# Deeper pipelining of the projection phase (z = x·U): one transpose bank and buffer per step, later z copies

A Trainium2 kernel in raw Bass, reviewed for correctness before it was run.

## The reference

~~~python
import numpy as np
import jax
import jax.numpy as jnp
def _softmax(x, axis=-1):
    return jax.nn.softmax(x, axis=axis)
def _gelu(x):
    return jax.nn.gelu(x, approximate=True)
def _silu(x):
    return jax.nn.silu(x)
def _sigmoid(x):
    return jax.nn.sigmoid(x)
def _layernorm(x, axis=-1, eps=1e-05):
    m = jnp.mean(x, axis=axis, keepdims=True)
    v = jnp.var(x, axis=axis, keepdims=True)
    return (x - m) / jnp.sqrt(v + eps)
def _scatter_add(tgt, idx, src, axis=0):
    return tgt.at[idx].add(src)
def _segment_sum(src, seg, n):
    return jax.ops.segment_sum(src, seg, n)
kernel_name = 'mk_gnn_resnorm_d1_gnn_r64_62be96'
def setup_inputs(seed: int=0):
    np.random.seed(seed)
    _w = jnp.asarray
    def _rec_inputs():
        import jax
        import jax.numpy as jnp
        _gk = jax.random.key(seed)
        x = -0.0002117 + 1 * jax.random.normal(jax.random.fold_in(_gk, 1), (100000, 256), jnp.float32)
        _s = jax.random.randint(jax.random.fold_in(_gk, 2), (12500,), 0, 100000, jnp.int32)
        _d = jax.random.randint(jax.random.fold_in(_gk, 3), (12500,), 0, 100000, jnp.int32)
        _loop = jnp.arange(100000, dtype=jnp.int32)
        src = jnp.concatenate([_s, _d, _loop])
        dst = jnp.concatenate([_d, _s, _loop])
        _o = jnp.argsort(dst, stable=True)
        src = src[_o]
        dst = dst[_o]
        return (x, src, dst)
    x, src, dst = _rec_inputs()
    def _L0_gnn_setup():
        import jax, jax.numpy as jnp
        import numpy as np
        N, D_DIM, K, R = (100000, 256, 4, 16)
        E_RAND = 25000
        ETA, LAM, C = (0.5, 0.1, 0.5)
        key = jax.random.key(seed)
        k1, k2, k3, k4 = jax.random.split(key, 4)
        Z = jax.random.normal(k1, (N, D_DIM), jnp.float32)
        U = jax.random.normal(k2, (K, D_DIM, R), jnp.float32) / np.float32(np.sqrt(D_DIM))
        Dmat = jax.random.normal(k3, (D_DIM, D_DIM), jnp.float32) / np.float32(np.sqrt(D_DIM))
        head_w = jnp.ones((K,), jnp.float32) / K
        rnd = jax.random.randint(k4, (2, E_RAND), 0, N)
        loops = jnp.stack([jnp.arange(N), jnp.arange(N)])
        edge_index = jnp.concatenate([rnd, loops], axis=1)
        return {'Z': Z, 'U': U, 'Dmat': Dmat, 'head_w': head_w, 'edge_index': edge_index}
    _L0_gnn_all = _L0_gnn_setup()
    _L0_gnn_in = {k: v for k, v in _L0_gnn_all.items() if k in ('U', 'Dmat', 'head_w')}
    del _L0_gnn_all
    return {'x': x, 'src': src, 'dst': dst, 'L0_gnn_U': _L0_gnn_in['U'], 'L0_gnn_Dmat': _L0_gnn_in['Dmat'], 'L0_gnn_head_w': _L0_gnn_in['head_w']}
def reference(x, src, dst, L0_gnn_U, L0_gnn_Dmat, L0_gnn_head_w):
    import jax
    import jax.numpy as jnp
    def _L0_gnn_ref(Z, U, Dmat, head_w, edge_index):
        import jax, jax.numpy as jnp
        import numpy as np
        N, D_DIM, K, R = (100000, 256, 4, 16)
        E_RAND = 25000
        ETA, LAM, C = (0.5, 0.1, 0.5)
        src, dst = (edge_index[0], edge_index[1])
        scale = np.float32(np.sqrt(R))
        ZU = jnp.einsum('nd,kdr->knr', Z, U)
        zs = ZU[:, src, :]
        zd = ZU[:, dst, :]
        logits = (zs * zd).sum(-1) / scale
        seg_max = jax.vmap(lambda l: jax.ops.segment_max(l, dst, num_segments=N))(logits)
        exp_l = jnp.exp(logits - seg_max[:, dst])
        seg_sum = jax.vmap(lambda e: jax.ops.segment_sum(e, dst, num_segments=N))(exp_l)
        alpha = exp_l / (seg_sum[:, dst] + 1e-16)
        weighted = alpha[..., None] * zs
        agg = jax.vmap(lambda w_: jax.ops.segment_sum(w_, dst, num_segments=N))(weighted)
        w = jax.nn.softmax(head_w)
        ssa = jnp.einsum('k,knr,kdr->nd', w, agg, U)
        Z_half = (1.0 - C) * Z + C * ssa
        DZ = Z_half @ Dmat.T
        residual = Z_half - DZ @ Dmat
        grad_step = Z_half + ETA * (residual @ Dmat)
        return jax.nn.relu(grad_step - ETA * LAM)
    edge_index = jnp.stack([src, dst])
    x = _layernorm(x + _L0_gnn_ref(x, L0_gnn_U, L0_gnn_Dmat, L0_gnn_head_w, edge_index), axis=-1)
    return x
_drawn_inputs = setup_inputs
def setup_inputs(seed=0):
    import zlib
    import numpy as np
    out = dict(_drawn_inputs(seed))
    spreads = {'L0_gnn_head_w': (0.25, 0.2)}
    factors = {}
    for name, (base, spread) in spreads.items():
        noise = np.random.default_rng([zlib.crc32(name.encode()), seed]).standard_normal(out[name].shape)
        drawn = base * np.exp(spread * noise) if base else spread * noise
        out[name] = jnp.asarray(drawn.astype(out[name].dtype))
    for name, factor in factors.items():
        out[name] = (out[name] * factor).astype(out[name].dtype)
    return out
~~~

## The kernel before

This version passed the check below.

Parts that the change does not touch are left out, as marked.

~~~python
import concourse.bass as bass
from concourse import mybir
from contextlib import ExitStack
N, D, K, R, E = 100000, 256, 4, 16, 125000
F = K * R
P = 128
HALVES = D // P
ETA, LAM, C = 0.5, 0.1, 0.5
EPS_SUM, EPS_LN = 1e-16, 1e-5
BIG = 1.0e38
BN = 1024
BT = BN // P
HB = BN // 2
HT = BT // 2
NBLOCKS = -(-N // BN)
LAST_BASE = N - BN
SLOTS = 4
BTURNS = NBLOCKS // SLOTS
ET = 125
TG = 25
GE = ET * TG
GROUPS = E // GE
GPAIRS = GROUPS // 2
TILES = GROUPS * TG
WIN = P
CT = 5
CHUNKS = TG // CT
KJ = K * TG
GB = GE // BN
TB = 2 * GB
XB = 3
PLAIN = 5
assert all(GE * (g - 1) - (E - N) >= BN * GB * (g - 2 * PLAIN + 1) for g in range(2 * PLAIN, GROUPS))
CTURNS = GPAIRS - PLAIN
HP = P // K
STEPS = BT // 2
IQ = 8
ROW = -(-TG // 4) * 4
SPR = TG + 1
def build(nc, x, src, dst, U, Dmat, head_w, out):
    f32, i32 = mybir.dt.float32, mybir.dt.int32
    ALU, ACT, AX = mybir.AluOpType, mybir.ActivationFunctionType, mybir.AxisListType
    ctx = ExitStack()
    with ctx:
        def sb(name, shape, dt=f32):
            return ctx.enter_context(nc.sbuf_tensor(name, shape, dt))
        def sem(name):
            return ctx.enter_context(nc.semaphore(name))
        def sem4(name):
            return [sem(f"{name}{p}") for p in range(SLOTS)]
        def sem2(name):
            return [sem(f"{name}{p}") for p in range(2)]
        ps = [ctx.enter_context(nc.psum_tensor(f"bank{b}", [P, 512], f32)) for b in range(8)]
        z_dram = nc.dram_tensor("z_dram", [N + WIN, F], f32).ap()
        num_dram = nc.dram_tensor("num_dram", [F, N + GE], f32).ap()
        den_dram = nc.dram_tensor("den_dram", [K, N + GE], f32).ap()
        rden_dram = nc.dram_tensor("rden_dram", [K, N], f32).ap()
        dst_pad = nc.dram_tensor("dst_pad", [1, E + 2], i32).ap()
        ident = sb("ident", [P, P])
        iota_i = sb("iota_i", [P, P + 1], i32)
        iota_row = sb("iota_row", [P, P])
        iota_col = sb("iota_col", [P, 1])
        ones = sb("ones", [1, P])
        minus1 = sb("minus1", [1, 1], i32)
        U_sb = sb("U_sb", [P, HALVES, F])
        Mh = sb("Mh", [P, HALVES, D])
        G2 = sb("G2", [P, D])
        hw = sb("hw", [P, K])
        hwm = sb("hwm", [P, 1])
        hws = sb("hws", [P, 1])
        src_col = sb("src_col", [ET, TILES], i32)
        node_col = sb("node_col", [P, TILES])
        dst_rel = sb("dst_rel", [ET, TILES])
        first_i = sb("first_i", [1, GROUPS, ROW], i32)
        off_i = sb("off_i", [1, GROUPS, ROW], i32)
        gap_i = sb("gap_i", [1, GROUPS], i32)
        xs = [sb(f"xs{s}", [P, 2, HT, D]) for s in range(XB)]
        xT = [sb(f"xT{p}", [P, 2, HALVES, P]) for p in range(2)]
        zo = [sb(f"zo{s}", [P, 2, HT, F]) for s in range(SLOTS)]
        idx_g = [sb(f"idx_g{p}", [ET, TG], i32) for p in range(2)]
        zs = [sb(f"zs{p}", [ET, TG, F]) for p in range(2)]
        zw = [sb(f"zw{p}", [WIN, TG, F]) for p in range(2)]
        dst_b = sb("dst_b", [P, TG, ET], i32)
        rows_i = [sb(f"rows_i{p}", [KJ, ET + 2], i32) for p in range(2)]
        nodes_g = sb("nodes_g", [P, TG])
        rel_g = sb("rel_g", [ET, TG])
        spread = [sb(f"spread{p}", [WIN, CT, ET]) for p in range(2)]
        onehot = sb("onehot", [P, TG, WIN])
        prod = sb("prod", [ET, CT, K, R])
        logit = sb("logit", [ET, K, TG])
        rows = sb("rows", [KJ, ET + 2])
        pen = sb("pen", [KJ, ET + 1])
        pen_first = sb("pen_first", [KJ, ET])
        pen_last = sb("pen_last", [KJ, ET])
        fmax = sb("fmax", [KJ, ET])
        rmax = sb("rmax", [KJ, ET])
        m1 = sb("m1", [KJ, ET])
        m2 = sb("m2", [KJ, ET])
        shifted = sb("shifted", [KJ, ET])
        edge4 = sb("edge4", [1, 4, KJ])
        differ = sb("differ", [1, 2, KJ])
        fpen = sb("fpen", [1, K, SPR])
        bpen = sb("bpen", [1, K, SPR])
        fval = sb("fval", [1, K, SPR])
        bval = sb("bval", [1, K, SPR])
        run = sb("run", [1, K, SPR])
        back = sb("back", [1, K, SPR])
        besides = sb("besides", [1, 2, KJ])
        rrow = sb("rrow", [1, 2, K, R])
        rrow2 = sb("rrow2", [1, 2, K, R])
        rscale = sb("rscale", [P, 1])
        W = sb("W", [P, TG, 2, F])
        agg = [sb(f"agg{p}", [P, GE + WIN]) for p in range(2)]
        raw_i = onehot[:ET, :, :].rearrange("p t e -> p (t e)")[:, 0:2 * ET * IQ].bitcast(i32).rearrange("p (s c) -> p s c", s=2)
        raw_f = W[:ET, :, :, :].rearrange("p t a f -> p (t a f)")[:, 0:2 * ET * IQ].rearrange("p (s c) -> p s c", s=2)
        def part(buf, start, size):
            return buf[:, :, :].rearrange("p t f -> p (t f)")[:, start:start + size]
        xs.append(part(dst_b, 0, BT * D).bitcast(f32).rearrange("p (h t d) -> p h t d", h=2, t=HT))
        dst_col = part(zs[0], 0, TILES)
        first_all = part(zw[0], 0, TILES)
        D_sb = part(zw[1], 0, HALVES * D).rearrange("p (h d) -> p h d", h=HALVES)
        DtD = part(zw[1], HALVES * D, HALVES * D).rearrange("p (h d) -> p h d", h=HALVES)
        Uw = part(zw[1], 2 * HALVES * D, HALVES * 2 * F).rearrange("p (h a f) -> p h a f", h=HALVES, a=2)
        rden = [sb(f"rden{p}", [P, GB * BN // HP]) for p in range(2)]
        nd = [sb(f"nd{p}", [P, 2, HB]) for p in range(2)]
        aggn = [sb(f"aggn{p}", [P, HT, P]) for p in range(2)]
        AB, LI = P, P + 2 * KJ
        stats = sb("stats", [P, BT, 6])
        mv = [sb(f"mv{p}", [P, BT, 2]) for p in range(2)]
        varm = [sb(f"varm{p}", [P, 2, BT]) for p in range(2)]
        minus_half = sb("minus_half", [P, BT])
        rstd = [sb(f"rstd{p}", [P, BT]) for p in range(2)]
        nmr = [sb(f"nmr{p}", [P, BT]) for p in range(2)]
        const_step = sem("const_step")
        w_in = sem("w_in")
        pad_out = sem("pad_out")
        idx_float = sem("idx_float")
        idx_ps = sem("idx_ps")
        idx_sb = sem("idx_sb")
        prep_pe = sem("prep_pe")
        prep_dve = sem("prep_dve")
        prep_act = sem("prep_act")
        gate = sem("gate")
        x_in = sem4("x_in")
        xt_ps = sem4("xt_ps")
        xt_sb = [sem(f"xt_sb{m}") for m in range(2)]
        xt_used = [sem(f"xt_used{m}") for m in range(2)]
        z_sb = sem2("z_sb")
        z_out = sem4("z_out")
        idx_ready = sem2("idx_ready")
        gathered = [[sem(f"gathered{p}_{c}") for c in range(CHUNKS)] for p in range(2)]
        zw_in = sem2("zw_in")
        rows_in = sem2("rows_in")
        cols_g = sem("cols_g")
        spread_done = sem2("spread_done")
        zd_ps = sem2("zd_ps")
        prod_done = sem2("prod_done")
        logit_done = sem2("logit_done")
        oh_done = sem("oh_done")
        flag_step = sem("flag_step")
        flag_ps = sem("flag_ps")
        lrow_ps = sem("lrow_ps")
        scan_step = sem("scan_step")
        ab_ps = sem("ab_ps")
        chain_step = sem("chain_step")
        li_ps = sem("li_ps")
        r_exp = sem("r_exp")
        r_ps = sem("r_ps")
        shifted_ps = sem("shifted_ps")
        p_done = sem("p_done")
        w_done = sem2("w_done")
        agg_ps = sem("agg_ps")
        agg_step = sem("agg_step")
        flushed = sem2("flushed")
        x2_in = [sem(f"x2_in{s}") for s in range(XB)]
        den_in = sem2("den_in")
        rden_sb = sem2("rden_sb")
        rden_out = sem2("rden_out")
        nd_in = sem2("nd_in")
        quot = sem2("quot")
        xt2_ps = sem2("xt2_ps")
        xt2_sb = [sem(f"xt2_sb{m}") for m in range(2)]
        g_ps = sem2("g_ps")
        h_done = sem2("h_done")
        stat_step = sem2("stat_step")
        norm_step = sem2("norm_step")
        normed = sem2("normed")
        out_done = [sem(f"out_done{s}") for s in range(XB)]
        CONSTS = 14
        W_IN = 16 * 9
        PREP_IDX = 9
        PREP = 21
        FLAG, SCAN, CHAIN, AGG, STAT = 9, 5, 9, 2 + 2 * TG, 2 * BT + 2
        def block_base(b):
            return LAST_BASE if isinstance(b, int) and b == NBLOCKS - 1 else b * BN
        def block_rows(t, base):
            return t[bass.ds(base, BN), :].rearrange("(h p t) d -> p h (t d)", h=2, t=HT)
        def blocks(eng, body):
            def turn(i, slots):
                for s in range(slots):
                    body(i, s, s % 2, i * SLOTS + s, i * (SLOTS // 2) + s // 2)
            turn(0, SLOTS)
            with eng.Fori(1, BTURNS) as i:
                turn(i, SLOTS)
            turn(BTURNS, NBLOCKS - BTURNS * SLOTS)
        def group_pairs(eng, body):
            for par in range(2):
# ... lines 208 to 216 left out
        def last_halves():
            return [(b // TB, b // GB % 2, range(b % TB, b % TB + min(GB, NBLOCKS - b)))
                    for b in range(CTURNS * TB, NBLOCKS, GB)]
        def last_blocks():
            return [(ti, j) for ti, half, js in last_halves() for j in js]
        def den_range(ti, half):
            base, n = (ti * 2 + half) * GB * BN, GB * BN
            if isinstance(ti, int):
                n = min(n, N - base)
            return bass.ds(base, n), n // HP
        def block_of(ti, j):
            return ti * TB + j, j % 2, ti * (TB // 2) + j // 2, j % XB, ti * (TB // XB) + j // XB
        def free(eng, sem_, value):
            if not isinstance(value, int) or value > 0:
                eng.wait_ge(sem_, value)
        def z_stored(eng):
            for s in range(SLOTS):
                eng.wait_ge(z_out[s], 16 * len(range(s, NBLOCKS, SLOTS)))
        def row_values(eng_type, table, g, limit):
            return nc.values_load_multi_w_load_instructions(
# ... lines 237 to 242 left out
        def _(sp):
            for h in range(HALVES):
                sp.dma_start(U_sb[:, h, :].rearrange("p (k r) -> p k r", k=K),
                             U[:, h * P:(h + 1) * P, :].rearrange("k p r -> p k r")).then_inc(w_in, 16)
                sp.dma_start(D_sb[:, h, :], Dmat[h * P:(h + 1) * P, :]).then_inc(w_in, 16)
# ... lines 248 to 257 left out
            def load_x(i, s, par, b, n):
                free(sp, xt_ps[s], 4 * i)
                sp.dma_start(xs[s][:, :, :, :].rearrange("p h t d -> p h (t d)"),
                             block_rows(x, block_base(b))).then_inc(x_in[s], 16)
                if isinstance(b, int) and b < SLOTS:
                    return
                store_z(i - 1, s, par, b - SLOTS, n - SLOTS // 2)
            def store_z(i, s, par, b, n):
                sp.wait_ge(z_sb[par], n + 1)
                if isinstance(b, int) and b == NBLOCKS - 1:
                    sp.wait_ge(z_out[(b - 1) % SLOTS], 16 * ((b - 1) // SLOTS + 1))
                sp.dma_start(z_dram[bass.ds(block_base(b), BN), :].rearrange("(h p t) f -> p h (t f)", h=2, t=HT),
                             zo[s][:, :, :, :].rearrange("p h t f -> p h (t f)")).then_inc(z_out[s], 16)
            blocks(sp, load_x)
            for b in range(NBLOCKS - SLOTS, NBLOCKS):
                store_z(b // SLOTS, b % SLOTS, b % 2, b, b // 2)
            sp.wait_ge(prep_dve, PREP_IDX)
            sp.wait_ge(pad_out, 32)
            sp.wait_ge(w_in, W_IN)
            z_stored(sp)
            def load_group(i, par, g, ti):
                if ti is not None:
                    sp.wait_ge(flushed[par], 32 * i)
                    passed(sp)
# ... lines 282 to 291 left out
                for t, n0 in enumerate(row_values(mybir.EngineType.SP, first_i, g, N - 1)):
                    sp.dma_start(zw[par][:, t, :], z_dram[bass.ds(n0, WIN), :]).then_inc(zw_in[par], 16)
                if ti is not None:
                    store_rden(ti, par)
                    for j in range(GB * par, GB * (par + 1)):
# ... lines 297 to 311 left out
            def load_block(ti, j):
# ... lines 313 to 326 left out
                passed(sp)
                sp.dma_start(xs[s][:, :, :, :].rearrange("p h t d -> p h (t d)"),
                             block_rows(x, base)).then_inc(x2_in[s], 16)
            group_pairs(sp, load_group)
# ... lines 331 to 340 left out
            for s in range(XB):
                sp.wait_ge(out_done[s], 16 * len(range(s, NBLOCKS, XB)))
        @block.gpsimd
        def _(pool):
# ... lines 345 to 362 left out
            def gather(i, par, g, ti):
# ... lines 364 to 369 left out
                for t in range(TG):
                    pool.indirect_dma_start(
                        out=zs[par][:, t, :], out_offset=None, in_=z_dram[:, :],
                        in_offset=bass.IndirectOffsetOnAxis(ap=idx_g[par][:, t:t + 1], axis=0),
                        ).then_inc(gathered[par][t // CT], 16)
                    if t % 8 == 7 and ti is not None:
                        if par == 1:
                            normalise(ti, t // 8)
                        elif not isinstance(ti, int):
                            normalise(ti - 1, GB + t // 8)
            def normalise(ti, j):
                b, par, n, s, ns = block_of(ti, j)
                pool.wait_ge(stat_step[par], STAT * (n + 1))
                free(pool, normed[par], BT * n)
                pool.tensor_tensor(rstd[par][:, :], varm[par][:, 0, :], minus_half[:, :], ALU.pow
                                   ).then_inc(norm_step[par], 1)
# ... lines 386 to 389 left out
                passed(pool)
                for t in range(BT):
                    v = xs[s][:, t // HT, t % HT, :]
                    pool.tensor_scalar(v, v, rstd[par][:, t:t + 1], nmr[par][:, t:t + 1], ALU.mult, ALU.add
                                       ).then_inc(normed[par], 1)
                pool.wait_ge(normed[par], BT * (n + 1))
                if isinstance(b, int) and b == NBLOCKS - 1:
                    pool.wait_ge(out_done[(b - 1) % XB], 16 * ((b - 1) // XB + 1))
                pool.dma_start(block_rows(out, block_base(b)),
                               xs[s][:, :, :, :].rearrange("p h t d -> p h (t d)")).then_inc(out_done[s], 16)
            group_pairs(pool, gather)
            for j in range(GB):
# ... lines 402 to 405 left out
        def _(pe):
            pe.wait_ge(const_step, CONSTS)
            n = 0
            for s in range(2):
                for c in range(IQ):
                    pe.wait_ge(idx_float, 2)
                    if n >= 2:
                        pe.wait_ge(idx_sb, n - 1)
                    pe.transpose(ps[n % 2][:ET, 0:ET], raw_f[:, s, c * ET:(c + 1) * ET],
                                 ident[:ET, :ET]).then_inc(idx_ps, 1)
                    n += 1
            pe.wait_ge(idx_sb, 2 * IQ)
            for c in range(2):
                pe.matmul(ps[2 + c][:, 0:TILES // 2], ones[:, :], dst_col[0:1, c * TILES // 2:(c + 1) * TILES // 2],
                          start=True, stop=True).then_inc(prep_pe, 1)
            pe.wait_ge(w_in, W_IN)
            for a in range(HALVES):
                for b in range(HALVES):
                    mm = pe.matmul(ps[4 + a][:, 0:D], D_sb[:, b, a * P:(a + 1) * P], D_sb[:, b, :],
                                   start=b == 0, stop=b == HALVES - 1)
                mm.then_inc(prep_pe, 1)
            pe.wait_ge(prep_act, 3)
            for a in range(HALVES):
                for b in range(HALVES):
                    mm = pe.matmul(ps[6 + a][:, 0:D], DtD[:, b, a * P:(a + 1) * P], D_sb[:, b, :],
                                   start=b == 0, stop=b == HALVES - 1)
                mm.then_inc(prep_pe, 1)
            pe.wait_ge(prep_dve, PREP)
            for h in range(HALVES):
                mm = pe.matmul(ps[4][:, 0:D], Uw[:, h, :, :].rearrange("p a f -> p (a f)"), Mh[:, h, :],
                               start=h == 0, stop=h == HALVES - 1)
            mm.then_inc(prep_pe, 1)
            def transposes(m, x_sb, bank, ps_sem):
                for u in range(2):
                    t = 2 * m + u
                    for h in range(HALVES):
                        tr = pe.transpose(ps[bank][:, (u * HALVES + h) * P:(u * HALVES + h + 1) * P],
                                          x_sb[:, t // HT, t % HT, h * P:(h + 1) * P], ident[:, :])
                tr.then_inc(ps_sem, 1)
            def block_a(i, s, par, b, n):
                pe.wait_ge(x_in[s], 16 * (i + 1))
                def zmm(m):
                    pe.wait_ge(xt_sb[m % 2], 2 * b + m // 2 + 1)
                    if m == 0:
                        free(pe, z_sb[par], n)
                    for u in range(2):
                        t = 2 * m + u
                        for h in range(HALVES):
                            mm = pe.matmul(ps[2 + par][:, t * F:(t + 1) * F], xT[m % 2][:, u, h, :], U_sb[:, h, :],
                                           start=h == 0, stop=h == HALVES - 1)
                    mm.then_inc(xt_used[m % 2], 1)
                for m in range(BT // 2):
                    free(pe, xt_sb[m % 2], 2 * b + m // 2)
                    transposes(m, xs[s], m % 2, xt_ps[s])
                    if m:
                        zmm(m - 1)
                zmm(BT // 2 - 1)
            blocks(pe, block_a)
            def block_step(ti, j, m):
                b, par, n, s, ns = block_of(ti, j)
                if m == 0:
                    pe.wait_ge(x2_in[s], 16 * (ns + 1))
                if m < STEPS:
                    free(pe, xt2_sb[m % 2], 2 * b + m // 2)
                    transposes(m, xs[s], 4 + m % 2, xt2_ps[par])
                if m:
                    gradient(ti, j, m - 1)
            def gradient(ti, j, m):
                b, par, n, s, ns = block_of(ti, j)
                pe.wait_ge(xt2_sb[m % 2], 2 * b + m // 2 + 1)
                if m == 0:
                    pe.wait_ge(quot[par], n + 1)
                if m >= 2:
                    pe.wait_ge(h_done[par], 4 * n + m - 1)
                else:
                    free(pe, h_done[1 - par], 4 * (n + par))
                for u in range(2):
                    t = 2 * m + u
                    hf, uu = t // HT, t % HT
                    o = ps[6 + m % 2][:, u * D:(u + 1) * D]
                    for h in range(HALVES):
                        pe.matmul(o, xT[m % 2][:, u, h, :], Mh[:, h, :], start=h == 0, stop=False)
                    mm = pe.matmul(o, aggn[par][hf * F:(hf + 1) * F, uu, :], G2[hf * F:(hf + 1) * F, :],
                                   start=False, stop=True)
                mm.then_inc(g_ps[par], 1)
            def group_b(i, par, g, ti):
                def beside(*steps):
                    if ti is not None:
                        for k in steps:
                            block_step(ti, GB * par + k // (STEPS + 1), k % (STEPS + 1))
                beside(0, 1)
                pe.wait_ge(flag_step, FLAG * g + 1)
                free(pe, agg_step, (g - 1) * AGG + 1)
                for n, c in enumerate((0, 1, ET, ET + 1)):
                    tr = pe.transpose(ps[3][0:1, n * KJ:(n + 1) * KJ], rows[:, c:c + 1], ident[:KJ, :KJ])
                tr.then_inc(flag_ps, 1)
                pe.wait_ge(zw_in[par], (i + 1) * TG * 16)
                for c in range(CHUNKS):
# ... lines 504 to 508 left out
                    for u in range(CT):
                        mm = pe.matmul(ps[2][:ET, u * F:(u + 1) * F], spread[c % 2][:, u, :],
                                       zw[par][:, c * CT + u, :], start=True, stop=True)
                    mm.then_inc(zd_ps[par], 1)
                    beside(c + 2)
                pe.wait_ge(logit_done[par], (i + 1) * CHUNKS)
# ... lines 515 to 519 left out
                pe.transpose(ps[3][0:1, AB:AB + KJ], rmax[:, 0:1], ident[:KJ, :KJ])
                pe.transpose(ps[3][0:1, AB + KJ:AB + 2 * KJ], rmax[:, ET - 1:ET], ident[:KJ, :KJ]).then_inc(ab_ps, 1)
                beside(8)
                pe.wait_ge(chain_step, CHAIN * g + 7)
                pe.matmul(ps[3][:KJ, LI:LI + 1], besides[:, 0, :], ones[:, 0:1], start=True, stop=True)
                pe.matmul(ps[3][:KJ, LI + 1:LI + 2], besides[:, 1, :], ones[:, 0:1], start=True, stop=True).then_inc(li_ps, 1)
                beside(9)
                pe.wait_ge(scan_step, SCAN * g + 5)
                passed(pe)
                pe.wait_ge(r_exp, g + 1)
                pe.matmul(ps[3][:, LI + 2:LI + 3], rrow2[0:1, :, :, :].rearrange("a b k r -> a (b k r)"), ones[:, 0:1],
                          start=True, stop=True).then_inc(r_ps, 1)
                pe.transpose(ps[3][:ET, AB:AB + KJ], shifted[:, :], ident[:KJ, :KJ]).then_inc(shifted_ps, 1)
                beside(10, 11)
                pe.wait_ge(w_done[par], i + 1)
                pe.wait_ge(oh_done, g + 1)
                for t in range(TG):
                    q = t // 4
                    if t % 4 == 0:
                        if q in (2, 4):
                            beside(11 + q // 2)
                        free(pe, agg_step, g * AGG + (2 + 8 * (q - 1) if q >= 2 else 0))
                    pe.matmul(ps[q % 2][:, (t % 4) * P:(t % 4 + 1) * P], W[:ET, t, :, :].rearrange("p a f -> p (a f)"),
                              onehot[:ET, t, :], start=True, stop=True).then_inc(agg_ps, 1)
                beside(14)
            group_pairs(pe, group_b)
            for ti, j in last_blocks():
                for m in range(STEPS + 1):
                    block_step(ti, j, m)
        @block.scalar
        def _(act):
            act.wait_ge(prep_dve, PREP_IDX + 2)
            act.activation(hw[:, :], hw[:, :], ACT.Exp, bias=hwm[:, :], accum_out=hws[:, :]).then_inc(prep_act, 1)
            for a in range(HALVES):
                act.wait_ge(prep_pe, 3 + a)
                act.activation(DtD[:, a, :], ps[4 + a][:, 0:D], ACT.Copy).then_inc(prep_act, 1)
            act.wait_ge(prep_pe, 7)
            act.activation(G2[:, :], ps[4][:, 0:D], ACT.Copy).then_inc(prep_act, 1)
            def block_a(i, s, par, b, n):
                for m in range(1, BT // 2, 2):
                    act.wait_ge(xt_ps[s], 4 * i + m + 1)
                    free(act, xt_used[1], 2 * b + m // 2)
                    act.activation(xT[1][:, :, :, :].rearrange("p u h n -> p (u h n)"), ps[1][:, :], ACT.Copy
                                   ).then_inc(xt_sb[1], 1)
                if par == 1:
                    act.wait_ge(xt_used[1], 2 * b + 2)
                    free(act, z_out[s], 16 * i)
                    act.activation(zo[s][:, :, :, :].rearrange("p h t f -> p (h t f)"), ps[3][:, :], ACT.Copy
                                   ).then_inc(z_sb[1], 1)
            blocks(act, block_a)
            def copy_step(ti, j, m):
                b, par, n, s, ns = block_of(ti, j)
                act.wait_ge(xt2_ps[par], 4 * n + m + 1)
                if m >= 2:
                    act.wait_ge(g_ps[par], 4 * n + m - 1)
                else:
                    free(act, g_ps[1 - par], 4 * (n + par))
                act.activation(xT[m % 2][:, :, :, :].rearrange("p u h n -> p (u h n)"), ps[4 + m % 2][:, :], ACT.Copy
                               ).then_inc(xt2_sb[m % 2], 1)
            def group_b(i, par, g, ti):
                def beside(*steps):
                    if ti is not None:
                        for k in steps:
                            copy_step(ti, GB * par + k // STEPS, k % STEPS)
                beside(*range(8))
                act.wait_ge(chain_step, CHAIN * g + 9)
                free(act, r_ps, g)
                act.activation(rrow2[:, :, :, :].rearrange("a b k r -> a (b k r)"),
                               rrow[:, :, :, :].rearrange("a b k r -> a (b k r)"), ACT.Exp).then_inc(r_exp, 1)
                beside(8)
                act.wait_ge(shifted_ps, g + 1)
                free(act, agg_ps, g * TG)
                act.activation(W[:ET, :, 1, :].rearrange("p t (k r) -> p t k r", k=K),
                               ps[3][:ET, AB:AB + KJ].rearrange("p (k t) -> p t k", k=K).unsqueeze(3).to_broadcast([ET, TG, K, R]),
                               ACT.Exp).then_inc(p_done, 1)
                beside(9)
                act.wait_ge(r_ps, g + 1)
                free(act, agg_step, g * AGG)
                act.activation(rscale[:, :], ps[3][:, LI + 2:LI + 3], ACT.Copy).then_inc(agg_step, 1)
                act.wait_ge(agg_step, g * AGG + 1)
                free(act, flushed[par], 32 * i)
                gap = act.value_load(gap_i[0:1, bass.ds(g, 1)], min_val=0, max_val=GE)
                act.activation(agg[par][:, 0:1], agg[1 - par][:, bass.ds(gap, 1)], ACT.Copy, scale=rscale[:, :]
                               ).then_inc(agg_step, 1)
                offs = row_values(mybir.EngineType.Activation, off_i, g, GE - 1)
                for t in range(TG):
                    bank = ps[(t // 4) % 2]
                    off = offs[t]
                    if t in (4, 12):
                        beside(10 + t // 12)
# ... lines 610 to 615 left out
                    act.activation(agg[par][:, bass.ds(off + 1, WIN - 1)], bank[:, (t % 4) * P + 1:(t % 4 + 1) * P],
                                   ACT.Copy).then_inc(agg_step, 1)
                n0 = act.value_load(first_i[0:1, bass.ds(g, 1), 0:1].rearrange("a g t -> a (g t)"), min_val=0, max_val=N - 1)
                act.wait_ge(agg_step, (g + 1) * AGG)
# ... lines 620 to 623 left out
            for ti, j in last_blocks():
                for m in range(STEPS):
                    copy_step(ti, j, m)
        @block.vector
        def _(dve):
# ... lines 629 to 639 left out
                                    ).then_inc(idx_sb, 1)
                    n += 1
            for c in range(2):
                half = slice(c * TILES // 2, (c + 1) * TILES // 2)
                dve.wait_ge(prep_pe, 1 + c)
                dve.tensor_copy(first_all[:, half], ps[2 + c][:, 0:TILES // 2]).then_inc(prep_dve, 1)
            dve.wait_ge(prep_dve, 4)
            dve.tensor_scalar(node_col[:, :], first_all[:, :], iota_col[:, :], None, ALU.add).then_inc(prep_dve, 1)
            dve.tensor_tensor(dst_rel[:, :], dst_col[:, :], first_all[:ET, :], ALU.subtract).then_inc(prep_dve, 1)
            by_group = first_all[0:1, :].rearrange("a (g t) -> a g t", t=TG)
            dve.tensor_copy(first_i[:, :, 0:TG], by_group).then_inc(prep_dve, 1)
            dve.tensor_tensor(off_i[:, :, 0:TG], by_group,
                              by_group[:, :, 0:1].to_broadcast([1, GROUPS, TG]), ALU.subtract).then_inc(prep_dve, 1)
            dve.tensor_tensor(gap_i[:, 1:GROUPS], by_group[:, 1:GROUPS, 0], by_group[:, 0:GROUPS - 1, 0],
                              ALU.subtract).then_inc(prep_dve, 1)
            dve.tensor_reduce(hwm[:, :], hw[:, :], AX.X, ALU.max).then_inc(prep_dve, 1)
            dve.wait_ge(prep_dve, PREP_IDX + 1)
            dve.tensor_scalar(hwm[:, :], hwm[:, :], -1.0, None, ALU.mult).then_inc(prep_dve, 1)
            dve.wait_ge(prep_act, 1)
            dve.reciprocal(hws[:, :], hws[:, :]).then_inc(prep_dve, 1)
            dve.wait_ge(prep_dve, PREP_IDX + 3)
            dve.tensor_scalar(hw[:, :], hw[:, :], hws[:, :], None, ALU.mult).then_inc(prep_dve, 1)
            dve.wait_ge(prep_dve, PREP_IDX + 4)
            for a in range(2):
                dve.tensor_tensor(Uw[:, :, a, :].rearrange("p h (k r) -> p h k r", k=K),
                                  U_sb[:, :, :].rearrange("p h (k r) -> p h k r", k=K),
                                  hw[:, :].unsqueeze(1).unsqueeze(3).to_broadcast([P, HALVES, K, R]), ALU.mult
                                  ).then_inc(prep_dve, 1)
            for a in range(HALVES):
                dve.wait_ge(prep_pe, 5 + a)
                dve.tensor_tensor(Mh[:, a, :], D_sb[:, a, :], ps[6 + a][:, 0:D], ALU.subtract).then_inc(prep_dve, 1)
            dve.wait_ge(prep_dve, PREP_IDX + 8)
            for a in range(HALVES):
                dve.tensor_scalar(Mh[:, a, :], Mh[:, a, :], C * ETA, None, ALU.mult).then_inc(prep_dve, 1)
            dve.wait_ge(prep_dve, PREP_IDX + 10)
            for a in range(HALVES):
                diag = Mh[:, a, a * P:(a + 1) * P]
                dve.scalar_tensor_tensor(diag, ident[:, :], C, diag, ALU.mult, ALU.add).then_inc(prep_dve, 1)
            def block_a(i, s, par, b, n):
                for m in range(0, BT // 2, 2):
                    dve.wait_ge(xt_ps[s], 4 * i + m + 1)
                    free(dve, xt_used[0], 2 * b + m // 2)
                    dve.tensor_copy(xT[0][:, :, :, :].rearrange("p u h n -> p (u h n)"), ps[0][:, :]
                                    ).then_inc(xt_sb[0], 1)
                if par == 0:
                    dve.wait_ge(xt_used[1], 2 * b + 2)
                    free(dve, z_out[s], 16 * i)
                    dve.tensor_copy(zo[s][:, :, :, :].rearrange("p h t f -> p (h t f)"), ps[2][:, :]
                                    ).then_inc(z_sb[0], 1)
            blocks(dve, block_a)
            def quotients(par, n):
                dve.wait_ge(nd_in[par], 16 * 2 * (K + 1) * (n + 1))
                free(dve, g_ps[par], 4 * n)
                dve.tensor_tensor(aggn[par][:, :, :], nd[par][:, 0, :].rearrange("q (n t) -> q t n", t=HT),
                                  nd[par][:, 1, :].rearrange("q (n t) -> q t n", t=HT), ALU.mult).then_inc(quot[par], 1)
            def reciprocals(ti, half):
                dve.wait_ge(den_in[half], 16 * K * (ti + 1))
                w = den_range(ti, half)[1]
                dve.tensor_scalar(rden[half][:, 0:w], rden[half][:, 0:w], EPS_SUM, None, ALU.add).then_inc(rden_sb[half], 1)
                dve.wait_ge(rden_sb[half], 2 * ti + 1)
                dve.reciprocal(rden[half][:, 0:w], rden[half][:, 0:w]).then_inc(rden_sb[half], 1)
            def residual_step(ti, j, m):
                b, par, n, s, ns = block_of(ti, j)
                if m == 0:
                    free(dve, stat_step[1 - par], STAT * (n + par))
                h, u = 2 * m // HT, 2 * m % HT
                dve.wait_ge(g_ps[par], 4 * n + m + 1)
                pair = xs[s][:, h, u:u + 2, :].rearrange("p t d -> p (t d)")
                dve.scalar_tensor_tensor(pair, ps[6 + m % 2][:, :], ETA * LAM, pair, ALU.max, ALU.add
                                         ).then_inc(h_done[par], 1)
                dve.wait_ge(h_done[par], 4 * n + m + 1)
                for t in (2 * m, 2 * m + 1):
                    dve.bn_stats(stats[:, t, :], xs[s][:, t // HT, t % HT, :]).then_inc(stat_step[par], 1)
                if m == 2 and not (isinstance(b, int) and b == NBLOCKS - 1):
                    quotients(1 - par, n + par)
                if m < STEPS - 1:
                    return
                dve.wait_ge(stat_step[par], STAT * n + BT)
                passed(dve)
                for t in range(BT):
                    dve.bn_aggr(mv[par][:, t, :], stats[:, t, :]).then_inc(stat_step[par], 1)
                dve.wait_ge(stat_step[par], STAT * n + 2 * BT)
                free(dve, norm_step[par], 2 * n)
                dve.tensor_scalar(varm[par][:, 0, :], mv[par][:, :, 1], EPS_LN, None, ALU.add).then_inc(stat_step[par], 1)
                dve.tensor_scalar(varm[par][:, 1, :], mv[par][:, :, 0], -1.0, None, ALU.mult).then_inc(stat_step[par], 1)
            def group_b(i, par, g, ti):
                def beside(*steps):
                    if ti is not None:
                        for k in steps:
                            residual_step(ti, GB * par + k // STEPS, k % STEPS)
                if isinstance(ti, int) and par == 0:
                    reciprocals(0, 0)
                    quotients(0, 0)
# ... lines 733 to 788 left out
                for c in range(CHUNKS):
                    logits(c)
                    if c + 2 < CHUNKS:
                        spreads(c + 2)
                    if c == 2 and ti is not None:
                        reciprocals(ti + par, 1 - par)
                    if c in (0, 1, 3):
# ... lines 796 to 851 left out
            for n, (ti, half, js) in enumerate(last_halves()):
                for j in js:
                    for m in range(STEPS):
                        residual_step(ti, j, m)
                    if (n, j) == (0, js[0]):
                        for later in last_halves()[1:]:
                            reciprocals(*later[:2])
def kernel(x, src, dst, L0_gnn_U, L0_gnn_Dmat, L0_gnn_head_w):
# ... lines 860 to 865 left out
    for name, a in named.items():
        a = np.ascontiguousarray(a)
        arrays[f"in_{name}"] = a
        args.append(nc.dram_tensor(f"in_{name}", a.shape, mybir.dt.from_np(a.dtype), kind="ExternalInput").ap())
    args.append(nc.dram_tensor("out", (N, D), mybir.dt.float32, kind="ExternalOutput").ap())
# ... lines 871 to 874 left out
~~~

## The change

The first phase transposes each block of x on TensorE, copies the transposes to SBUF and multiplies them with U. The change gives each of the four steps of a block its own PSUM bank (`XT_BANK = (0, 1, 4, 5)`), its own `xT` buffer and its own pair of semaphores. TensorE can then run its transposes two steps ahead of the matmuls that use them. The copies of the finished z move into the next block's work on VectorE and ScalarE, so that neither engine stalls on the end of the current block.

~~~diff
--- before.py
+++ after.py
@@ -74,9 +74,9 @@
         first_i = sb("first_i", [1, GROUPS, ROW], i32)
         off_i = sb("off_i", [1, GROUPS, ROW], i32)
         gap_i = sb("gap_i", [1, GROUPS], i32)
         xs = [sb(f"xs{s}", [P, 2, HT, D]) for s in range(XB)]
-        xT = [sb(f"xT{p}", [P, 2, HALVES, P]) for p in range(2)]
+        xT = [sb(f"xT{m}", [P, 2, HALVES, P]) for m in range(STEPS)]
         zo = [sb(f"zo{s}", [P, 2, HT, F]) for s in range(SLOTS)]
         idx_g = [sb(f"idx_g{p}", [ET, TG], i32) for p in range(2)]
         zs = [sb(f"zs{p}", [ET, TG, F]) for p in range(2)]
         zw = [sb(f"zw{p}", [WIN, TG, F]) for p in range(2)]
@@ -123,8 +123,9 @@
         Uw = part(zw[1], 2 * HALVES * D, HALVES * 2 * F).rearrange("p (h a f) -> p h a f", h=HALVES, a=2)
         rden = [sb(f"rden{p}", [P, GB * BN // HP]) for p in range(2)]
         nd = [sb(f"nd{p}", [P, 2, HB]) for p in range(2)]
         aggn = [sb(f"aggn{p}", [P, HT, P]) for p in range(2)]
+        XT_BANK = (0, 1, 4, 5)
         AB, LI = P, P + 2 * KJ
         stats = sb("stats", [P, BT, 6])
         mv = [sb(f"mv{p}", [P, BT, 2]) for p in range(2)]
         varm = [sb(f"varm{p}", [P, 2, BT]) for p in range(2)]
@@ -142,10 +143,10 @@
         prep_act = sem("prep_act")
         gate = sem("gate")
         x_in = sem4("x_in")
         xt_ps = sem4("xt_ps")
-        xt_sb = [sem(f"xt_sb{m}") for m in range(2)]
-        xt_used = [sem(f"xt_used{m}") for m in range(2)]
+        xt_sb = [sem(f"xt_sb{m}") for m in range(STEPS)]
+        xt_used = [sem(f"xt_used{m}") for m in range(STEPS)]
         z_sb = sem2("z_sb")
         z_out = sem4("z_out")
         idx_ready = sem2("idx_ready")
         gathered = [[sem(f"gathered{p}_{c}") for c in range(CHUNKS)] for p in range(2)]
@@ -444,23 +445,24 @@
                 tr.then_inc(ps_sem, 1)
             def block_a(i, s, par, b, n):
                 pe.wait_ge(x_in[s], 16 * (i + 1))
                 def zmm(m):
-                    pe.wait_ge(xt_sb[m % 2], 2 * b + m // 2 + 1)
+                    pe.wait_ge(xt_sb[m], b + 1)
                     if m == 0:
                         free(pe, z_sb[par], n)
                     for u in range(2):
                         t = 2 * m + u
                         for h in range(HALVES):
-                            mm = pe.matmul(ps[2 + par][:, t * F:(t + 1) * F], xT[m % 2][:, u, h, :], U_sb[:, h, :],
+                            mm = pe.matmul(ps[2 + par][:, t * F:(t + 1) * F], xT[m][:, u, h, :], U_sb[:, h, :],
                                            start=h == 0, stop=h == HALVES - 1)
-                    mm.then_inc(xt_used[m % 2], 1)
-                for m in range(BT // 2):
-                    free(pe, xt_sb[m % 2], 2 * b + m // 2)
-                    transposes(m, xs[s], m % 2, xt_ps[s])
-                    if m:
-                        zmm(m - 1)
-                zmm(BT // 2 - 1)
+                    mm.then_inc(xt_used[m], 1)
+                for m in range(STEPS):
+                    free(pe, xt_sb[m], b)
+                    transposes(m, xs[s], XT_BANK[m], xt_ps[s])
+                    if m >= 2:
+                        zmm(m - 2)
+                zmm(STEPS - 2)
+                zmm(STEPS - 1)
             blocks(pe, block_a)
             def block_step(ti, j, m):
                 b, par, n, s, ns = block_of(ti, j)
                 if m == 0:
@@ -555,19 +557,22 @@
                 act.activation(DtD[:, a, :], ps[4 + a][:, 0:D], ACT.Copy).then_inc(prep_act, 1)
             act.wait_ge(prep_pe, 7)
             act.activation(G2[:, :], ps[4][:, 0:D], ACT.Copy).then_inc(prep_act, 1)
             def block_a(i, s, par, b, n):
-                for m in range(1, BT // 2, 2):
+                if par == 0 and not (isinstance(b, int) and b == 0):
+                    copy_z(b - 1, (s - 1) % SLOTS, i - (s == 0))
+                for m in range(1, STEPS, 2):
                     act.wait_ge(xt_ps[s], 4 * i + m + 1)
-                    free(act, xt_used[1], 2 * b + m // 2)
-                    act.activation(xT[1][:, :, :, :].rearrange("p u h n -> p (u h n)"), ps[1][:, :], ACT.Copy
-                                   ).then_inc(xt_sb[1], 1)
-                if par == 1:
-                    act.wait_ge(xt_used[1], 2 * b + 2)
-                    free(act, z_out[s], 16 * i)
-                    act.activation(zo[s][:, :, :, :].rearrange("p h t f -> p (h t f)"), ps[3][:, :], ACT.Copy
-                                   ).then_inc(z_sb[1], 1)
+                    free(act, xt_used[m], b)
+                    act.activation(xT[m][:, :, :, :].rearrange("p u h n -> p (u h n)"), ps[XT_BANK[m]][:, :], ACT.Copy
+                                   ).then_inc(xt_sb[m], 1)
+            def copy_z(b, s, i):
+                act.wait_ge(xt_used[STEPS - 1], b + 1)
+                free(act, z_out[s], 16 * i)
+                act.activation(zo[s][:, :, :, :].rearrange("p h t f -> p (h t f)"), ps[3][:, :], ACT.Copy
+                               ).then_inc(z_sb[1], 1)
             blocks(act, block_a)
+            copy_z(NBLOCKS - 1, (NBLOCKS - 1) % SLOTS, (NBLOCKS - 1) // SLOTS)
             def copy_step(ti, j, m):
                 b, par, n, s, ns = block_of(ti, j)
                 act.wait_ge(xt2_ps[par], 4 * n + m + 1)
                 if m >= 2:
@@ -675,18 +680,20 @@
             for a in range(HALVES):
                 diag = Mh[:, a, a * P:(a + 1) * P]
                 dve.scalar_tensor_tensor(diag, ident[:, :], C, diag, ALU.mult, ALU.add).then_inc(prep_dve, 1)
             def block_a(i, s, par, b, n):
-                for m in range(0, BT // 2, 2):
+                for m in range(0, STEPS, 2):
                     dve.wait_ge(xt_ps[s], 4 * i + m + 1)
-                    free(dve, xt_used[0], 2 * b + m // 2)
-                    dve.tensor_copy(xT[0][:, :, :, :].rearrange("p u h n -> p (u h n)"), ps[0][:, :]
-                                    ).then_inc(xt_sb[0], 1)
-                if par == 0:
-                    dve.wait_ge(xt_used[1], 2 * b + 2)
-                    free(dve, z_out[s], 16 * i)
-                    dve.tensor_copy(zo[s][:, :, :, :].rearrange("p h t f -> p (h t f)"), ps[2][:, :]
-                                    ).then_inc(z_sb[0], 1)
+                    free(dve, xt_used[m], b)
+                    dve.tensor_copy(xT[m][:, :, :, :].rearrange("p u h n -> p (u h n)"), ps[XT_BANK[m]][:, :]
+                                    ).then_inc(xt_sb[m], 1)
+                    if m == 0 and par == 1:
+                        copy_z(b - 1, s - 1, i)
+            def copy_z(b, s, i):
+                dve.wait_ge(xt_used[STEPS - 1], b + 1)
+                free(dve, z_out[s], 16 * i)
+                dve.tensor_copy(zo[s][:, :, :, :].rearrange("p h t f -> p (h t f)"), ps[2][:, :]
+                                ).then_inc(z_sb[0], 1)
             blocks(dve, block_a)
             def quotients(par, n):
                 dve.wait_ge(nd_in[par], 16 * 2 * (K + 1) * (n + 1))
                 free(dve, g_ps[par], 4 * n)
~~~

## The check

The check is the build for the chip, then a run in the instruction-level simulator with its race detector on. The run must end, and the outputs must be finite and agree with the reference within bounds. The ways it can end:

A. it passes
B. a data race: two accesses to the same memory (SBUF, PSUM or DRAM) that nothing orders, a PSUM bank conflict among them
C. a semaphore race: a wait that different increments can meet, or an increment or clear that is not ordered with a wait and can change what the wait sees
D. deadlock or hang: instructions wait on each other for ever, whether the build finds the cycle, the simulator stops, or the run times out
E. NaN or inf turns up in an output or on the way
F. wrong values: finite, but they differ from the reference by more than the check allows
G. a read of memory that was never written or still holds another tile's data, or an access out of bounds
H. the build refuses the kernel: no space, an operand or instruction that the hardware rules do not allow, or a check of the builder such as low-precision accumulation
I. the chip stops the program with an error

## The review, before the run

**Least trusted place: bank 4 where the preparation meets block 0.** Before the change the first phase used banks 0 to 3. Now `XT_BANK` adds banks 4 and 5, which the weight preparation also uses, so each bank's last preparation reader needs an order before the first transpose.

- Banks 0 and 1 (index transposes): PE waits `idx_sb, 2 * IQ`. Safe.
- Banks 2 and 3 (`first_all`): read by DVE before `prep_dve` reaches `PREP`, which PE waits for. Safe.
- Bank 5 (`DtD[:, 1]`): read by ACT as its third `prep_act` increment; PE does `pe.wait_ge(prep_act, 3)`. Safe.
- Bank 4: after that wait, PE writes the G2 product into `ps[4][:, 0:D]` and raises `prep_pe` to 7. ACT then does `act.wait_ge(prep_pe, 7)` and `act.activation(G2[:, :], ps[4][:, 0:D], ACT.Copy)`, which raises `prep_act` to 4. PE never waits for `prep_act` 4.

PE's path from there in block 0:

- It waits for `x_in[0]` ≥ 16, a load of x that depends on no G2 work in the code shown.
- `free(pe, xt_sb[m], b)` has b = 0, an int that is not positive, so it emits nothing for m = 0, 1, 2.
- `transposes(2, ..., XT_BANK[2], ...)` writes all 512 columns of `ps[4]`, and `zmm(0)` comes only after it.

So no wait on ACT stands between ACT's read of G2 and PE's overwrite. Eight transposes come first, so ACT would usually finish in time, but that is timing and not order. The Trainium skill page on PSUM also makes a TensorE write beside a ScalarE read of one bank and quadrant a collision.

The old code was ordered here. Bank 4 was next written in the block steps of the second phase, after PE had waited many times on ACT's later `xt_sb[1]` increments.

**Steady state of the first phase.**

- Transpose banks: PE waits `xt_sb[m]` ≥ b, so block b-1's copy is done. Safe from block 1 on.
- `xT[m]`: the copier waits `xt_used[m]` ≥ b and `zmm(m)` waits `xt_sb[m]` ≥ b+1. One increment of each per block. Safe.
- z banks 2 and 3: `copy_z` waits `xt_used[STEPS - 1]` ≥ b+1, and PE is in order, so all of z is there. `zmm(0)` waits `z_sb[par]` ≥ n before rewriting. Safe.
- `zo`: DVE passes (b-1, s-1, i). ACT passes `(s - 1) % SLOTS` and `i - (s == 0)`, which gives slot 3 of the turn before when s = 0. At loop turn 1 the wait is for 0, which is harmless.
- Tail: NBLOCKS = 98. Block 96 is copied by DVE inside block 97; block 97 by the trailing ACT call with slot 1, turn 24. Each `z_sb` reaches 49, as `store_z` needs.

**Deadlock.** DVE's `copy_z(b - 1)` needs block b-1's matmuls, which PE issues before block b, and an old store. ACT's deferred copy needs the previous block and an old store. SP's store of b-4 needs copies made at b-3, whose x is already loaded. No cycle.

**Hand-over to the second phase.**

- Bank 3's last reader is ACT. SP's `z_stored` covers it before any group data arrives.
- Banks 4 and 5: PE waited `xt_sb[2]` and `xt_sb[3]` for block 97.
- `xT[0]` and `xT[1]`: ACT rewrites them after `xt2_ps`, behind PE's last reads. Safe.

**Space.** `xT` grows by 4 KiB to 8 KiB per partition; the named tensors sum to about 190 KB against roughly 208 KiB usable. Four more semaphores make about 105. Eight banks as before.

**Numerics.** Arithmetic and shapes are unchanged.

Chances: A 9%, B 83%, C 2%, D 2%, E 0.5%, F 1.5%, G 0.5%, H 1%, I 0.5%.

Forecast: B.

## The result

The version failed with a data race.

~~~text
PsumBankConflict: PSUM bank conflict (core 0): Activation READ(bank4) and the earlier PE WRITE(bank4) both use PSUM bank 4, partitions 0-31, and nothing orders them: the earlier instruction is PE instruction #40 and engine Activation is only synchronized with PE instructions through #28. Two engines may not access one 2048-byte PSUM bank within the same 32-partition quadrant at the same time, reads included and whether or not their bytes overlap (here partitions 0-127 on PE and 0-127 on Activation): the bank is one single-ported RAM per partition and the hardware does not arbitrate. On trn2 the NEFF runs to completion and NRT reports TRAINIUM_NC_ERROR_TYPE_PSUM_COLLISION (NRT_EXEC_COMPLETED_WITH_ERR, code 1004), a colliding read can return corrupted data and a colliding Activation or DVE write is mostly dropped; measured for every pairing of a PE write, an Activation read or write and a DVE read or write in one block, clean across quadrants and across banks. Order the two with a semaphore wait, or put them on different banks. (neuron-cc's scheduler fences such pairs, in a pass concourse does not run; Tile serializes the accesses to each PSUM bank.)
Prior Instruction I-5157 :  PE Matmult out=[dt.float32@bank4_set+384:[[512, 128], [1, 128]]] in=[dt.float32@ident_set:[[128, 128], [1, 128]], dt.float32@xs0_set+1408:[[2048, 128], [1, 128]]] start_tensor_calc=True stop_tensor_calc=True is_transpose=True tile_size=(128, 128) tile_position=(0, 0)  update:S[xt_ps0]++1
Current Instruction I-7659 : ACT Activation wait:S[prep_pe]>=7 out=[dt.float32@G2_set:[[256, 128], [1, 256]]] in=[dt.float32@bank4_set:[[512, 128], [1, 256]], 0, 1, 0] func=ActivationFunctionType.Copy  update:S[prep_act]++1
~~~

## The repair

A later version passed the same check. Against the failing version:

~~~diff
--- before.py
+++ after.py
@@ -437,18 +437,19 @@
                                start=h == 0, stop=h == HALVES - 1)
             mm.then_inc(prep_pe, 1)
             def transposes(m, x_sb, bank, ps_sem):
                 for u in range(2):
                     t = 2 * m + u
                     for h in range(HALVES):
                         tr = pe.transpose(ps[bank][:, (u * HALVES + h) * P:(u * HALVES + h + 1) * P],
                                           x_sb[:, t // HT, t % HT, h * P:(h + 1) * P], ident[:, :])
                 tr.then_inc(ps_sem, 1)
+            pe.wait_ge(prep_act, 4)
             def block_a(i, s, par, b, n):
                 pe.wait_ge(x_in[s], 16 * (i + 1))
                 def zmm(m):
                     pe.wait_ge(xt_sb[m], b + 1)
                     if m == 0:
                         free(pe, z_sb[par], n)
                     for u in range(2):
                         t = 2 * m + u
                         for h in range(HALVES):
~~~

## Why

The change puts the third transposes of every block on PSUM bank 4, through `XT_BANK = (0, 1, 4, 5)`. The weight preparation also uses bank 4. Its last product there goes through `pe.matmul(ps[4][:, 0:D], Uw[...], Mh[...])`, and ScalarE reads it with `act.activation(G2[:, :], ps[4][:, 0:D], ACT.Copy)`. No wait made TensorE hold back until that read was done.

The instruction numbers in the message can be counted out. Before the first block TensorE issues 16 index transposes, 2 broadcasts of the indices, 4 matmuls for DtD, 4 for Mh and 2 for G2. That makes 28. The last one raises `prep_pe` to 7, which ScalarE's copy waits for, so ScalarE knows TensorE "through #28".

In block 0, `transposes(0, ...)` is #29 to #32, m = 1 is #33 to #36, and m = 2 is #37 to #40. The reported one, #40, has u = 1 and h = 1. Its output starts at column (1·2 + 1)·128 = 384 and its input at 1024 + 256 + 128 = 1408 in `xs0`, both as printed.

The waits on that path do not help:

- `pe.wait_ge(prep_act, 3)` covers the Exp and the two DtD copies. The G2 copy is the fourth increment of `prep_act`.
- `pe.wait_ge(prep_dve, PREP)` precedes the G2 matmul and concerns VectorE.
- `pe.wait_ge(x_in[s], 16 * (i + 1))` is met by a load of x, with no tie to G2 in the lines shown.
- `free(pe, xt_sb[m], b)` emits nothing at b = 0, and `zmm(0)` with its first wait on a copy comes after the m = 2 transposes.

The clash is wider than a shared bank. #37 and #38 write columns 0 to 255, the ones the G2 copy reads. The reported #40 writes columns 384 to 511, beside them.

In the version before, the first phase transposed into banks 0 and 1 only. Bank 4 was next written by `block_step`, after TensorE had waited for `xt_sb[1]` increments that ScalarE makes later than its G2 copy.

The repair is the one added line, `pe.wait_ge(prep_act, 4)`, ahead of `blocks(pe, block_a)`. ScalarE raises `prep_act` four times in order, and the fourth sits on the G2 copy itself, so the value 4 means that read has completed. Every transpose of the first phase comes after the wait. This removes the race at its source and does not merely quiet the check. It adds no cycle: in TensorE's code the G2 matmul that feeds the copy stands before the wait, and the copy needs nothing later from TensorE. The other lines of that diff are context.

The failing run shows the first conflict only. The later version passed the same check with this one addition, so nothing else in the change fails it. The evidence does not settle how far apart the two accesses were in simulated time. The message calls the TensorE write the earlier instruction.

## On a chip

It could do harm: the Trainium skill page "PSUM — Partial Sum Buffer" says that a TensorE write and a ScalarE access in one bank and quadrant at the same time raise a collision error and can give wrong data. By the code, a copy that runs late without colliding would still read transposed x in place of the G2 product, and every gradient step uses G2. Whether the two would meet on a chip depends on timing; a chip run is not shown.

## The review in hindsight

The review forecast B and named the pair that the tool reported. The step that decided it was to ask, for each bank new to the phase, who read it last and which count TensorE had waited for, which led to "PE never waits for `prep_act` 4". It also saw that `free` emits nothing at b = 0, so the steady-state waits give no cover in the first block.

One remark lacked support: "Eight transposes come first, so ACT would usually finish in time". The count of eight is right, but no timing was worked out, and the message lists the TensorE write as the earlier instruction. The forecast did not rest on that remark.

## What to carry to other kernels

When a phase is given more PSUM banks, look up the last reader of each new bank in the phase before, and find the wait by which the new writer knows that this reader has finished. Count the semaphore: here a wait for 3 covered the earlier copies and the read at stake was the fourth increment. Check the first trip on its own, because waits that guard reuse are often skipped at zero. Different columns of one bank are no defence, since the conflict is per bank and 32-partition quadrant.
